# A change to a kernel

A Trainium2 kernel in raw Bass. Each change is traced through the code before it is run; then its result is given, and at the end why.

## The inputs

From the reference program:

~~~python
kernel_name = 'mk_dlrm_tower_d1_rec_r8_a4c6dd'
~~~

The reference program's inputs, by name, type and shape:

~~~text
dense_ctx: float32 [2048, 16]
ids: int32 [2048, 16]
tbl_0: float32 [1000, 16]
tbl_1: float32 [1250, 16]
tbl_2: float32 [125000, 16]
tbl_3: float32 [12500, 16]
tbl_4: float32 [1250, 16]
tbl_5: float32 [1250, 16]
tbl_6: float32 [12500, 16]
tbl_7: float32 [125000, 16]
tbl_8: float32 [12500, 16]
tbl_9: float32 [1000, 16]
tbl_10: float32 [125000, 16]
tbl_11: float32 [12500, 16]
tbl_12: float32 [12500, 16]
tbl_13: float32 [125000, 16]
tbl_14: float32 [125000, 16]
tbl_15: float32 [1000, 16]
r_x0: float32 [2048, 39, 16]
W_top1: float32 [272, 512]
b_top1: float32 [512]
W_top2: float32 [512, 256]
b_top2: float32 [256]
W_top3: float32 [256, 1]
L0_rec_w: float32 [16, 16, 16]
L0_rec_alpha: float32 [624, 16]
L0_rec_hv: float32 [16, 16, 1]
~~~

## The kernel

This version passes the check below.

~~~python
import concourse.bass as bass
from concourse import mybir
from contextlib import ExitStack
F32 = mybir.dt.float32
BF16 = mybir.dt.bfloat16
I32 = mybir.dt.int32
F16 = mybir.dt.float16
ALU = mybir.AluOpType
ACT = mybir.ActivationFunctionType
P = 128
B = 2048
NT, D = 16, 16
NE = NT * D
F, H, K = 39, 16, 16
FPAD = 40
NW = 8
N1, N2 = 512, 256
SUB = 2
W = SUB * P
STEPS = B // W
NSC = 4
NOH = 6
HALF_H = H // 2
XT = FPAD * H // P
NPIECE, NPR = 5, 4
VOCAB = [1000, 1250, 125000, 12500, 1250, 1250, 12500, 125000, 12500, 1000, 125000, 12500, 12500, 125000, 125000, 1000]
DENSE_PAIRS = [(0, 1), (4, 5), (9, 15)]
DENSE = [t for pair in DENSE_PAIRS for t in pair]
NPAIR, NDENSE = len(DENSE_PAIRS), len(DENSE)
GATHERED = [7, 8, 10, 11, 12, 6, 13, 2, 3, 14]
E_WINDOWS = [[6, 13, 2, 3, 14], [7, 8, 10, 11, 12, 6, 13]]
E_WINDOW_OF = [0, 1, 0]
E_COL0 = [GATHERED.index(w[0]) * D for w in E_WINDOWS]
E_ROWS = [len(w) * D for w in E_WINDOWS]
NG = len(GATHERED) * D
VP = 125
CHUNKS = {t: VOCAB[t] // VP for t in DENSE}
CHUNK0 = {t: sum(CHUNKS[v] for v in DENSE[:n]) for n, t in enumerate(DENSE)}
NCH = sum(CHUNKS.values())
NA = 5
WINDOW = [min((NE * f) // F, NE - NW) for f in range(F)]
def meets(tables):
    return [c for c in range(3) if any((WINDOW[f] + i) // D in tables for f in range(16 * c, min(16 * c + 16, F)) for i in range(NW))]
assert sorted(GATHERED + DENSE) == list(range(NT))
assert all(t in E_WINDOWS[E_WINDOW_OF[c]] for t in GATHERED for c in meets([t]))
assert all(GATHERED[c // D:c // D + len(w)] == w for c, w in zip(E_COL0, E_WINDOWS))
OH_TERMS = [(c, n) for c in range(3) for n in range(NPAIR) if c in meets(DENSE_PAIRS[n])]
NOT = len(OH_TERMS)
NOT01 = sum(c < 2 for c, n in OH_TERMS)
assert all(c < 2 for c, n in OH_TERMS[:NOT01])
DENSE_PARTS = [(0, 0), (0, 1), (0, 2), (1, 0), (2, 0), (2, 1), (1, 1), (1, 2)]
LOW = slice(4 * D, 6 * D)
LOW_2 = slice(4 * D, 5 * D)
DB = 512
DENSE_BLOCKS, WEIGHT_BLOCKS = B // DB, N1 // DB
DROWS = (DENSE_BLOCKS + WEIGHT_BLOCKS) * D
DW = B + 2 * N1
C_ID, C_SE, C_BD, C_ROW = 0, P, 4 * P, 4 * P + K
C_DN = C_ROW + NCH
C_END = C_DN + 4
B_SX, B_SO, B_ID = 0, 3 * P, (3 + NOT) * P
B_END = B_ID + P
DG, DD = 4, 4
V_W, V_HV, V_B1 = 0, DD * H, DD * H + DD
V_B2, V_W3 = V_B1 + N1 // P, V_B1 + N1 // P + N2 // P
V_END = V_W3 + N2 // P
OH_ORDER = [(n, t, c) for n, pair in enumerate(DENSE_PAIRS) for c in range(max(CHUNKS[t] for t in pair)) for t in pair if c < CHUNKS[t]]
LAST_OF_PAIR = [max(k for k, o in enumerate(OH_ORDER) if o[0] == n) for n in range(NPAIR)]
X0_AFTER, X1_AFTER = 8, 42
DENSE_LEFT_AFTER, DENSE_LOW_AFTER = 28, 33
X_AHEAD = 3
XB = 32
X_BLOCKS, X_GROUPS = FPAD * H // XB, P // XB
ALPHA_AFTER, C_AFTER = LAST_OF_PAIR[0], LAST_OF_PAIR[1]
FIRST_E_AFTER = NCH - 4
WHOLE = 4
UNITS = [(s, 0, W) for s in range(WHOLE)] + [(s, at, P) for s in range(WHOLE, STEPS) for at in (0, P)]
LAST = len(UNITS) - 1
LAST_UNIT_OF = [max(u for u, unit in enumerate(UNITS) if unit[0] == s) for s in range(STEPS)]
LAST_GATHERS = [[2, 3, 6, 13], [7, 8, 10, 11, 12], [14]]
LAST_ROWS = [4 * D, E_ROWS[1], E_ROWS[0]]
assert sorted(t for tables in LAST_GATHERS for t in tables) == sorted(GATHERED)
assert set(E_WINDOWS[0][:4]) == set(LAST_GATHERS[0]) and all(c > 0 for c in meets([10, 11, 12, 7, 8])) and meets([14]) == [2]
def uses_of(u):
    layer = [("b", u - 1)] if u > 0 else []
    y = [("y", u - 1)] if u > 0 else []
    if u < LAST:
        return [("eT", u)] + layer + [("a0", u)] + y + [("a1", u)]
    if u == LAST:
        return [("e0", u), ("e1", u), ("e2", u)] + layer + [("a0", u), ("a1", u)] + y
    return layer + y
USES = [use for u in range(LAST + 2) for use in uses_of(u)]
def emptied_in(u):
    if u == 0:
        return [("eT", u)]
    a0, a1, b, y = [(name, u - 1) for name in ("a0", "a1", "b", "y")]
    if u < LAST:
        return [a0, a1, ("eT", u), b, y]
    if u == LAST:
        return [("e0", u), a0, a1, ("e1", u), ("e2", u), b]
    return [a0, a1, ("y", LAST - 1), b, y]
def interaction_tower(nc, T, out):
    with ExitStack() as ctx:
        def sb(name, shape, dt=F32):
            return ctx.enter_context(nc.sbuf_tensor(name, shape, dt))
        def sem(name):
            return ctx.enter_context(nc.semaphore(name))
        const = sb("const", [P, C_END])
        ident = const[:, C_ID:C_ID + P]
        sel_e = const[:, C_SE:C_SE + 3 * P].rearrange("p (c r) -> p c r", c=3)
        bd_mask = const[:, C_BD:C_BD + K]
        vocab_row = const[:, C_ROW:C_ROW + NCH]
        pick = const[:, C_DN:C_DN + 4]
        sel_o_sb = sb("sel_o", [P, NOT * P], BF16)
        sel_o = sel_o_sb[:].rearrange("p (t r) -> p t r", t=NOT)
        small = sb("small", [P, NA + NCH, D])
        small_rest = sb("small_rest", [P, NA + NCH, D])
        small_parts = sb("small_parts", [P, NA + NCH, 4, D], BF16)
        idx_flat = sb("idx_flat", [96, NDENSE * B // 96], I32)
        idx_flat16 = sb("idx_flat16", [96, NDENSE * B // 96], F16)
        oh_t = sb("oh_t", [P, NPAIR, B], BF16)
        vectors = sb("vectors", [P, V_END])
        w_t = vectors[:, V_W:V_W + DD * H].rearrange("p (d h) -> p d h", d=DD)
        hv_t = vectors[:, V_HV:V_HV + DD]
        b1 = vectors[:, V_B1:V_B1 + N1 // P]
        b2 = vectors[:, V_B2:V_B2 + N2 // P]
        w3 = vectors[:, V_W3:V_W3 + N2 // P]
        w_diag = sb("w_diag", [P, DD, H * K])
        c_all = sb("c_all", [P, NPIECE, HALF_H, 32])
        sel_e2 = sb("sel_e2", [P, 2, 2, P])
        sel_o2 = sb("sel_o2", [P, NOT01, 2, P], BF16)
        dense_parts = sb("dense_parts", [P, DW], BF16)
        ids = sb("ids", [P, STEPS * SUB, NT], I32)
        e_nat = sb("e_nat", [P, STEPS * SUB, NG])
        e_t = sb("e_t", [P, 3, W])
        x_nat = [sb(f"x_nat{u}", [P, SUB, FPAD * H]) for u in range(2)]
        x_t = [sb(f"x_t{u}", [P, X_BLOCKS, XB, SUB]) for u in range(2)]
        z = sb("z", [P, 2, W])
        h1 = sb("h1", [P, N1 // P, W])
        h2 = sb("h2", [P, N2 // P, W])
        x0_even = sb("x0_even", [P, HALF_H * W])
        x1_even = sb("x1_even", [P, HALF_H * W])
        x2_even = sb("x2_even", [P, HALF_H * W])
        x0_odd = sb("x0_odd", [P, HALF_H * W])
        x1_odd = sb("x1_odd", [P, HALF_H * W])
        x2_odd = sb("x2_odd", [P, HALF_H * W])
        xp = [[x0_even, x0_odd], [x1_even, x1_odd], [x2_even, x2_odd]]
        prod = sb("prod", [P, NPR * HALF_H * W])
        piece = [prod[:, n * HALF_H * W:(n + 1) * HALF_H * W] for n in range(NPR)]
        sel_a_f, al_f = NA * DG * DD * 64 // 2, NPIECE * DD * 64
        sel_a_flat = prod[:, 0:sel_a_f].bitcast(BF16)
        sel_a = sel_a_flat.rearrange("p (m g r) -> p m g r", m=NA, g=DG)
        al = prod[:, sel_a_f:sel_a_f + al_f].rearrange("p (k d r) -> p k d r", k=NPIECE, d=DD)
        dense_f = (NPR - 1) * HALF_H * W
        dense = prod[0:DROWS, dense_f:dense_f + DB]
        dense_rest = prod[0:DROWS, dense_f + DB:dense_f + 2 * DB]
        dense_part = prod[0:DROWS, dense_f + 2 * DB:dense_f + 2 * DB + 3 * DB // 2].bitcast(BF16).rearrange("p (k n) -> p k n", k=3)
        idx2 = [x[:].bitcast(F16).rearrange("p (t b) -> p t b", b=B) for x in (x0_odd, x1_odd, x2_odd)]
        idx = [idx2[n // 2][:, n % 2, :] for n in range(NDENSE)]
        late = sb("late", [P, NOH * B // 2])
        onehot = [late[:, n * B // 2:(n + 1) * B // 2].bitcast(BF16) for n in range(NOH)]
        w1 = late[:, 0:2 * N1].rearrange("p (a n) -> p a n", a=2)
        w2 = late[:, 2 * N1:4 * N1].rearrange("p (c n) -> p c n", c=N1 // P)
        y = sb("y", [1, 2, W])
        bank = [ctx.enter_context(nc.psum_tensor(f"bank{k}", [P, 512], F32)) for k in range(8)]
        e_rep = bank[0:3]
        zp = bank[3]
        sc = bank[4:8]
        AL_BANK = bank[4:7]
        C_BANK = [bank[7][:, 128 * k:128 * k + 128] for k in range(4)] + [bank[4][:, 0:128]]
        ids_in = [sem("ids_in0"), sem("ids_in1")]
        idx_in, idx_cast, idx_out = sem("idx_in"), sem("idx_cast"), sem("idx_out")
        idx_all = [sem(f"idx_all{n}") for n in range(NDENSE)]
        const_in, vectors_in, small_in = sem("const_in"), sem("vectors_in"), sem("small_in")
        sel_o_in, sel_a_in, mlp_in = sem("sel_o_in"), sem("sel_a_in"), sem("mlp_in")
        x_nat_in = [sem(f"x_nat_in{u}") for u in range(2)]
        x_turned = [sem(f"x_turned{u}") for u in range(2)]
        x_t_out = [sem(f"x_t_out{u}") for u in range(2)]
        x_in = [[sem(f"x{c}_in{u}") for u in range(2)] for c in range(3)]
        gathered = [sem(f"gathered{u}") for u in range(LAST)]
        gathered_last = [sem(f"gathered_last{c}") for c in range(3)]
        dense_in, dense_cast, dense_left, dense_low = sem("dense_in"), sem("dense_cast"), sem("dense_left"), sem("dense_low")
        dense_out, dense_ready = sem("dense_out"), sem("dense_ready")
        small_hi, small_left, small_mid, small_lo = (sem(n) for n in ("small_hi", "small_left", "small_mid", "small_lo"))
        zeroed, diag_ready, sel_ready = sem("zeroed"), sem("diag_ready"), sem("sel_ready")
        oh_ready = [sem(f"oh_ready{n}") for n in range(NOH)]
        oh_used = [sem(f"oh_used{n}") for n in range(NOH)]
        oh_kept = sem("oh_kept")
        al_mm, al_ready, c_mm, c_ready = sem("al_mm"), sem("al_ready"), sem("c_mm"), sem("c_ready")
        sc_full = [sem(f"sc_full{k}") for k in range(NSC)]
        sc_free = [sem(f"sc_free{k}") for k in range(NSC)]
        et_ready = sem("et_ready")
        e_full = sem("e_full")
        prod_ready = sem("prod_ready")
        contracted = sem("contracted")
        z_ready = sem("z_ready")
        y_out = [sem("y_out0"), sem("y_out1")]
        def scratch(name, s):
            n = USES.index((name, s))
            return n % NSC, n // NSC
        idx_dram = nc.dram_tensor("idx16", [NDENSE, B], F16, kind="Internal").ap()
        dense_dram = nc.dram_tensor("dense_by_part", [DROWS, 3, DB], BF16, kind="Internal").ap()
        x_dram = nc.dram_tensor("x_by_f", [STEPS, XT * P, W], F32, kind="Internal").ap()
        block = ctx.enter_context(nc.Block())
        @block.sync
        def _(sp):
            ids_rows = T["ids"].rearrange("(g p) t -> p g t", p=P)
            x_rows = T["r_x0"].rearrange("(s p j) f h -> s p j (f h)", p=P, j=SUB)
            def load_x_nat(s):
                if s >= 2:
                    sp.wait_ge(x_turned[s % 2], 4 * (s // 2))
                sp.dma_start(x_nat[s % 2][:, :, 0:F * H], x_rows[s]).then_inc(x_nat_in[s % 2], 16)
            def store_x_t(s):
                sp.wait_ge(x_turned[s % 2], 4 * (s // 2 + 1))
                rows = x_dram[s].rearrange("(b r) (g n) -> g r b n", r=XB, g=X_GROUPS)
                for g in range(X_GROUPS):
                    sp.dma_start(rows[g], x_t[s % 2][XB * g:XB * g + XB].rearrange("p b i j -> p b (i j)")).then_inc(x_t_out[s % 2], 16)
            def load_x(c, s):
                rows, times = (32, 4) if c < 2 else (16, 8)
                src = x_dram[s, 2 * P * c:2 * P * c + rows * HALF_H].rearrange("(r o h) n -> r o (h n)", o=1, h=HALF_H)
                sp.dma_start(xp[c][s % 2][:], src.to_broadcast([rows, times, HALF_H * W])).then_inc(x_in[c][s % 2], 16)
            def load_dense_parts():
                sp.wait_ge(dense_out, 16)
                by_feature = dense_dram.rearrange("(a f) k n -> f k a n", f=D)
                for n, (part, w_part) in enumerate(DENSE_PARTS):
                    rows = dense_parts[D * n:D * n + D]
                    sp.dma_start(rows[:, 0:B].rearrange("f (a n) -> f a n", n=DB), by_feature[:, part, 0:DENSE_BLOCKS]).then_inc(dense_ready, 16)
                    sp.dma_start(rows[:, B:B + N1].rearrange("f (a n) -> f a n", n=DB), by_feature[:, w_part, DENSE_BLOCKS:]).then_inc(dense_ready, 16)
                sp.dma_start(dense_parts[LOW_2, B + N1:].rearrange("f (a n) -> f a n", n=DB), by_feature[:, 2, DENSE_BLOCKS:]).then_inc(dense_ready, 16)
            sp.dma_start(ids[:, 0:SUB], ids_rows[:, 0:SUB]).then_inc(ids_in[0], 16)
            sp.dma_start(small[:], T["alpha_and_tables"]).then_inc(small_in, 16)
            sp.dma_start(const[:], T["const"]).then_inc(const_in, 16)
            sp.dma_start(ids[:, SUB:], ids_rows[:, SUB:]).then_inc(ids_in[1], 16)
            sp.dma_start(vectors[:], T["vectors"]).then_inc(vectors_in, 16)
            sp.wait_ge(idx_out, 16)
            load_x_nat(0)
            for n in range(2, NDENSE):
                sp.dma_start(idx[n], idx_dram[n:n + 1, :].to_broadcast([P, B])).then_inc(idx_all[n], 16)
            sp.dma_start(sel_a_flat, T["sel_a"]).then_inc(sel_a_in, 16)
            sp.dma_start(sel_o_sb[:], T["const_b"][:, B_SO:B_SO + NOT * P]).then_inc(sel_o_in, 16)
            load_x_nat(1)
            for a in range(DENSE_BLOCKS + WEIGHT_BLOCKS):
                sp.dma_start(dense[D * a:D * a + D], T["dense_and_weights"][0:D, DB * a:DB * a + DB]).then_inc(dense_in, 16)
            store_x_t(0)
            load_x_nat(2)
            sp.wait_ge(x_t_out[0], 16 * X_GROUPS)
            for c in range(3):
                load_x(c, 0)
            sp.wait_ge(dense_low, 1)
            sp.dma_start(dense_dram, dense_part).then_inc(dense_out, 16)
            for c in range(2):
                last = LAST_OF_PAIR[c]
                sp.wait_ge(oh_ready[last % NOH], last // NOH + 1)
                if c == 0:
                    store_x_t(1)
                    load_x_nat(3)
                    sp.wait_ge(x_t_out[1], 16 * X_GROUPS)
                load_x(c, 1)
            load_dense_parts()
            last = LAST_OF_PAIR[2]
            sp.wait_ge(oh_ready[last % NOH], last // NOH + 1)
            load_x(2, 1)
            last = NCH - 1
            sp.wait_ge(oh_used[last % NOH], last // NOH + 1)
            sp.dma_start(w1, T["W_top1_z"]).then_inc(mlp_in, 16)
            sp.dma_start(w2, T["W_top2"].rearrange("(c p) n -> p c n", p=P)).then_inc(mlp_in, 16)
            for s in (2, 3):
                store_x_t(s)
                load_x_nat(s + 2)
            for s in range(2, STEPS):
                sp.wait_ge(x_t_out[s % 2], 16 * X_GROUPS * (s // 2 + 1))
                for c in range(3):
                    sp.wait_ge(prod_ready, NPIECE * LAST_UNIT_OF[s - 2] + min(2 * (c + 1), NPIECE))
                    load_x(c, s)
                if s + 2 < STEPS:
                    store_x_t(s + 2)
                    if s + 4 < STEPS:
                        load_x_nat(s + 4)
        @block.gpsimd
        def _(pool):
            def gather(g, t, landed):
                n = GATHERED.index(t)
                nc.gpsimd.indirect_dma_start(
                    e_nat[:, g, n * D:(n + 1) * D], None, T[f"tbl_{t}"],
                    bass.IndirectOffsetOnAxis(ap=ids[:, g, t:t + 1], axis=0)).then_inc(landed, 16)
            last = STEPS * SUB - 1
            for u, (s, at, wd) in enumerate(UNITS[:LAST]):
                if s < 2 and at == 0:
                    pool.wait_ge(ids_in[s], 16)
                for j in range(wd // P):
                    for t in GATHERED:
                        gather(SUB * s + at // P + j, t, gathered[u])
            for c, tables in enumerate(LAST_GATHERS):
                for t in tables:
                    gather(last, t, gathered_last[c])
        @block.scalar
        def _(act):
            act.dma_start(idx_flat[:], T["small_ids"].rearrange("t (a n) -> (t a) n", a=96 // NDENSE)).then_inc(idx_in, 16)
            act.wait_ge(idx_cast, 1)
            act.dma_start(idx_dram.rearrange("t (a n) -> (t a) n", a=96 // NDENSE), idx_flat16[:]).then_inc(idx_out, 16)
            act.wait_ge(small_in, 16)
            act.wait_ge(zeroed, 1)
            nc.scalar.activation(small_parts[:, :, 0, :], small[:], ACT.Copy).then_inc(small_hi, 1)
            act.wait_ge(idx_out, 16)
            for n in range(2):
                act.dma_start(idx[n], idx_dram[n:n + 1, :].to_broadcast([P, B])).then_inc(idx_all[n], 16)
            act.wait_ge(small_left, 1)
            nc.scalar.activation(small_parts[:, :, 1, :], small_rest[:], ACT.Copy).then_inc(small_mid, 1)
            def keep(n, g):
                last = LAST_OF_PAIR[n]
                act.wait_ge(oh_used[last % NOH], last // NOH + 1)
                nc.scalar.activation(oh_t[:, n, g * 512:(g + 1) * 512], bank[g][:], ACT.Copy).then_inc(oh_kept, 1)
            def copy_sel():
                act.wait_ge(const_in, 16)
                act.wait_ge(sel_o_in, 16)
                for l in range(2):
                    for a in range(2):
                        for src, dst, n in ((sel_e[:, 0:2], sel_e2[:], 2), (sel_o[:, 0:NOT01], sel_o2[:], NOT01)):
                            nc.scalar.activation(dst[:, :, l, 64 * a:64 * a + 64].rearrange("p t (f i) -> p t f i", i=4),
                                                 src.rearrange("p t (f l i) -> p t f l i", l=2, i=4)[:, :, :, l, :], ACT.Copy).then_inc(sel_ready, 1)
            def copy_al():
                for c in range(2):
                    act.wait_ge(al_mm, c + 1)
                    src = AL_BANK[c][:].rearrange("p (d f l i) -> p d f l i", d=DD, l=2, i=4)
                    for l in range(2):
                        nc.scalar.activation(al[:, 2 * c + l].rearrange("p d (f i) -> p d f i", i=4), src[:, :, :, l, :], ACT.Copy).then_inc(al_ready, 1)
                act.wait_ge(al_mm, 3)
                nc.scalar.activation(al[:, 4], AL_BANK[2][:, 0:DD * 64].rearrange("p (d r) -> p d r", d=DD), ACT.Copy).then_inc(al_ready, 1)
            def copy_c():
                act.wait_ge(c_mm, NPIECE)
                act.wait_ge(zeroed, 4)
                for first, pieces, src in ((0, 4, bank[7][:, 0:512]), (4, 1, bank[4][:, 0:128])):
                    for a in range(2):
                        rows = slice(64 * a, 64 * a + 64)
                        nc.scalar.activation(c_all[rows, first:first + pieces, :, 16 * a:16 * a + 16],
                                             src[rows].rearrange("p (k q o) -> p k q o", k=pieces, o=K), ACT.Copy).then_inc(c_ready, 1)
            def cast_dense(n):
                if n == 0:
                    act.wait_ge(dense_in, 16 * (DENSE_BLOCKS + WEIGHT_BLOCKS))
                else:
                    act.wait_ge(dense_left, 1)
                nc.scalar.activation(dense_part[:, n], dense if n == 0 else dense_rest, ACT.Copy).then_inc(dense_cast, 1)
            def copy_z(u):
                wd = UNITS[u][2]
                act.wait_ge(contracted, NPIECE * (u + 1))
                nc.scalar.activation(z[:, :, 0:wd], zp[:].rearrange("p (a n) -> p a n", a=2)[:, :, 0:wd], ACT.Copy).then_inc(z_ready, 1)
            def empty(name, s):
                k, before = scratch(name, s)
                src, free = sc[k], sc_free[k]
                act.wait_ge(sc_full[k], before + 1)
                if name == "eT":
                    wd = UNITS[s][2]
                    nc.scalar.activation(e_t[0:E_ROWS[0], 0, 0:wd], src[0:E_ROWS[0], 0:wd], ACT.Copy).then_inc(et_ready, 1)
                    nc.scalar.activation(e_t[0:E_ROWS[1], 1, 0:wd], src[0:E_ROWS[1], W:W + wd], ACT.Copy).then_inc(free, 1)
                elif name[0] == "e":
                    c = int(name[1])
                    nc.scalar.activation(e_t[0:LAST_ROWS[c], c, 0:P], src[0:LAST_ROWS[c], 0:P], ACT.Copy).then_inc(free, 1)
                elif name[0] == "a":
                    m, wd = 2 * int(name[1]), UNITS[s][2]
                    nc.scalar.activation(h1[:, m, 0:wd], src[:, 0:wd], ACT.Relu, bias=b1[:, m:m + 1])
                    nc.scalar.activation(h1[:, m + 1, 0:wd], src[:, W:W + wd], ACT.Relu, bias=b1[:, m + 1:m + 2]).then_inc(free, 1)
                elif name[0] == "b":
                    wd = UNITS[s][2]
                    nc.scalar.activation(h2[:, 0, 0:wd], src[:, 0:wd], ACT.Relu, bias=b2[:, 0:1])
                    nc.scalar.activation(h2[:, 1, 0:wd], src[:, W:W + wd], ACT.Relu, bias=b2[:, 1:2]).then_inc(free, 1)
                else:
                    step, at, wd = UNITS[s]
                    if s >= 2:
                        act.wait_ge(y_out[s % 2], 16 * (s // 2))
                    nc.scalar.activation(y[0:1, s % 2, 0:wd], src[0:1, 0:wd], ACT.Copy).then_inc(free, 1)
                    act.wait_ge(free, before + 1)
                    act.dma_start(out[step * W + at:step * W + at + wd].rearrange("b o -> o b"), y[0:1, s % 2, 0:wd]).then_inc(y_out[s % 2], 16)
            for g in range(4):
                keep(0, g)
            copy_al()
            cast_dense(0)
            cast_dense(1)
            copy_sel()
            for g in range(4):
                keep(1, g)
            copy_c()
            for name, of in emptied_in(0):
                empty(name, of)
            for g in range(4):
                keep(2, g)
            for u in range(1, LAST + 2):
                copy_z(u - 1)
                for name, of in emptied_in(u):
                    empty(name, of)
            for v in range(2):
                act.wait_ge(y_out[v], 16 * ((LAST + 2 - v) // 2))
        @block.vector
        def _(dve):
            nc.vector.memset(small_parts[:, :, 3, :], 0.0).then_inc(zeroed, 1)
            for u in range(2):
                nc.vector.memset(x_nat[u][:, :, F * H:], 0.0).then_inc(zeroed, 1)
            def transpose_x(s):
                u = s % 2
                dve.wait_ge(x_nat_in[u], 16 * (s // 2 + 1))
                if s >= 2:
                    dve.wait_ge(x_t_out[u], 16 * X_GROUPS * (s // 2))
                for j in range(SUB):
                    nc.vector.transpose(x_t[u][:, 0:16, :, j], x_nat[u][:, j, 0:4 * P].rearrange("p (c r a) -> p c a r", c=2, a=2)).then_inc(x_turned[u], 1)
                    nc.vector.transpose(x_t[u][:, 16:, :, j], x_nat[u][:, j, 4 * P:].rearrange("p (r a) -> p a r", a=2)).then_inc(x_turned[u], 1)
            dve.wait_ge(idx_in, 16)
            nc.vector.tensor_copy(idx_flat16[:], idx_flat[:]).then_inc(idx_cast, 1)
            nc.vector.memset(c_all[:], 0.0).then_inc(zeroed, 1)
            dve.wait_ge(small_hi, 1)
            nc.vector.tensor_tensor(small_rest[:], small[:], small_parts[:, :, 0, :], ALU.subtract).then_inc(small_left, 1)
            def small_lowest():
                dve.wait_ge(small_mid, 1)
                nc.vector.tensor_tensor(small_parts[:, :, 2, :], small_rest[:], small_parts[:, :, 1, :], ALU.subtract).then_inc(small_lo, 1)
            def diagonal():
                dve.wait_ge(vectors_in, 16)
                for dd in range(DD):
                    nc.vector.scalar_tensor_tensor(
                        out=w_diag[:, dd].rearrange("p (h k) -> p h k", k=K),
                        in0=w_t[:, dd].rearrange("p (h o) -> p h o", o=1).to_broadcast([P, H, K]), scalar=hv_t[:, dd:dd + 1],
                        in1=bd_mask.rearrange("p (o k) -> p o k", o=1).to_broadcast([P, H, K]), op0=ALU.mult, op1=ALU.mult).then_inc(diag_ready, 1)
            def dense_less(n):
                dve.wait_ge(dense_cast, n + 1)
                if n == 0:
                    nc.vector.tensor_tensor(dense_rest, dense, dense_part[:, 0], ALU.subtract).then_inc(dense_left, 1)
                else:
                    nc.vector.tensor_tensor(dense_part[:, 2], dense_rest, dense_part[:, 1], ALU.subtract).then_inc(dense_low, 1)
            dve.wait_ge(const_in, 16)
            for n, (pair, t, c) in enumerate(OH_ORDER):
                if c == 0:
                    dve.wait_ge(idx_all[DENSE.index(t)], 16)
                if n >= NOH:
                    dve.wait_ge(oh_used[n % NOH], n // NOH)
                row = CHUNK0[t] + c
                nc.vector.tensor_scalar(onehot[n % NOH][0:VP, :], idx[DENSE.index(t)][0:VP, :], vocab_row[0:VP, row:row + 1], None,
                                        ALU.is_equal).then_inc(oh_ready[n % NOH], 1)
                if n == 0:
                    small_lowest()
                if n == X0_AFTER:
                    dve.wait_ge(zeroed, 3)
                    transpose_x(0)
                if n == 20:
                    diagonal()
                if n == DENSE_LEFT_AFTER:
                    dense_less(0)
                if n == DENSE_LOW_AFTER:
                    dense_less(1)
                if n == X1_AFTER:
                    transpose_x(1)
            for u, (s, at, wd) in enumerate(UNITS):
                for c in range(3):
                    dve.wait_ge(x_in[c][s % 2], 16 * (s // 2 + 1))
                    dve.wait_ge(e_full, 3 * u + c + 1)
                    x = xp[c][s % 2][:].rearrange("p (h n) -> p h n", n=W)[:, :, at:at + wd]
                    for l in range(2 if c < 2 else 1):
                        n = NPIECE * u + 2 * c + l
                        if n >= NPR:
                            dve.wait_ge(contracted, n - NPR + 1)
                        if n == NPR - 1:
                            dve.wait_ge(dense_out, 16)
                        e = e_rep[c][:, l * W:l * W + wd].rearrange("p (o n) -> p o n", o=1).to_broadcast([P, HALF_H, wd])
                        nc.vector.tensor_tensor(piece[n % NPR][:, 0:HALF_H * wd].rearrange("p (h n) -> p h n", n=wd), x, e,
                                                ALU.mult).then_inc(prod_ready, 1)
                if u == 0:
                    transpose_x(2)
                if u + X_AHEAD < STEPS:
                    transpose_x(u + X_AHEAD)
        @block.tensor
        def _(pe):
            def fill(name, s):
                k, before = scratch(name, s)
                if before > 0:
                    pe.wait_ge(sc_free[k], before)
                return sc[k], sc_full[k]
            def emptied(name, s):
                k, before = scratch(name, s)
                pe.wait_ge(sc_free[k], before + 1)
            def lookup(n):
                pair, t, c = OH_ORDER[n]
                side = DENSE_PAIRS[pair].index(t)
                pe.wait_ge(oh_ready[n % NOH], n // NOH + 1)
                if pair > 0 and c == 0:
                    pe.wait_ge(oh_kept, 4 * pair)
                parts = small_parts[0:VP, NA + CHUNK0[t] + c].rearrange("p a d -> p (a d)")
                for g in range(4):
                    ins = nc.tensor.matmul(bank[g][64 * side:64 * side + 64, :], parts,
                                           onehot[n % NOH][0:VP, g * 512:(g + 1) * 512], start=c == 0, stop=c == CHUNKS[t] - 1)
                ins.then_inc(oh_used[n % NOH], 1)
            def sum_alpha(m):
                c, half = m // 2, m % 2
                rows = min(P, F * 16 - m * P)
                for g in range(DG):
                    dst = AL_BANK[c][32 * g:32 * g + 32, 0:DD * (P if c < 2 else 64)].rearrange("p (d r) -> p d r", d=DD)
                    for part in range(3):
                        ins = nc.tensor.matmul(dst[:, :, 64 * half:64 * half + 64],
                                               small_parts[0:rows, m, part:part + 2, :].rearrange("p a k -> p (a k)"),
                                               sel_a[0:rows, m, g].rearrange("p (d r) -> p d r", d=DD), start=part == 0, stop=part == 2)
                if half == 1 or m == NA - 1:
                    ins.then_inc(al_mm, 1)
            def sum_c(k):
                for dd in range(DD):
                    by_half = w_diag[:, dd].rearrange("p (q a k) -> p a q k", a=2, k=K)
                    for a in range(2):
                        ins = nc.tensor.matmul(C_BANK[k][64 * a:64 * a + 64, :], al[:, k, dd, :], by_half[:, a], start=dd == 0, stop=dd == DD - 1)
                ins.then_inc(c_mm, 1)
            def transpose_e(u):
                s, at, wd = UNITS[u]
                pe.wait_ge(gathered[u], 16 * len(GATHERED) * (wd // P))
                dst, full = fill("eT", u)
                for w in range(2):
                    for j in range(wd // P):
                        ins = nc.tensor.transpose(dst[0:E_ROWS[w], w * W + j * P:w * W + (j + 1) * P],
                                                  e_nat[:, SUB * s + at // P + j, E_COL0[w]:E_COL0[w] + E_ROWS[w]], ident)
                ins.then_inc(full, 1)
            def transpose_last(c):
                for landed in range(c + 1):
                    pe.wait_ge(gathered_last[landed], 16 * len(LAST_GATHERS[landed]))
                dst, full = fill(f"e{c}", LAST)
                col0 = E_COL0[E_WINDOW_OF[c]]
                nc.tensor.transpose(dst[0:LAST_ROWS[c], 0:P], e_nat[:, STEPS * SUB - 1, col0:col0 + LAST_ROWS[c]], ident).then_inc(full, 1)
            def spread_e(u, c):
                s, at, wd = UNITS[u]
                if u == 0:
                    pe.wait_ge(oh_kept, 4 * (NPAIR - 1) + c + 1)
                else:
                    pe.wait_ge(prod_ready, NPIECE * (u - 1) + min(2 * (c + 1), NPIECE))
                if u == LAST:
                    emptied(f"e{c}", u)
                    rows, window = LAST_ROWS[c], c
                else:
                    if c == 0:
                        pe.wait_ge(et_ready, u + 1)
                    if c == 1:
                        emptied("eT", u)
                    rows, window = E_ROWS[E_WINDOW_OF[c]], E_WINDOW_OF[c]
                for l in range(2 if c < 2 else 1):
                    terms = [(sel_e2[0:rows, c, l, :] if c < 2 else sel_e[0:rows, c, :], e_t[0:rows, window, 0:wd])]
                    terms += [(sel_o2[:, n, l, :] if c < 2 else sel_o[:, n, :], oh_t[:, a, s * W + at:s * W + at + wd])
                              for n, (cc, a) in enumerate(OH_TERMS) if cc == c]
                    for n, (sel, e) in enumerate(terms):
                        ins = nc.tensor.matmul(e_rep[c][:, l * W:l * W + wd], sel, e, start=n == 0, stop=n == len(terms) - 1)
                ins.then_inc(e_full, 1)
            def contract(k, u):
                wd = UNITS[u][2]
                if k == 0 and u == 0:
                    pe.wait_ge(oh_kept, 4 * NPAIR)
                if k == 0 and u > 0:
                    pe.wait_ge(z_ready, u)
                n = NPIECE * u + k
                pe.wait_ge(prod_ready, n + 1)
                for half in range(2):
                    for q in range(4):
                        pair = 4 * half + q
                        ins = nc.tensor.matmul(zp[32 * q:32 * q + 32, half * W:half * W + wd], c_all[:, k, pair, :],
                                               piece[n % NPR][:, pair * wd:(pair + 1) * wd],
                                               start=k == 0 and half == 0, stop=k == NPIECE - 1 and half == 1)
                ins.then_inc(contracted, 1)
            def dense_layer(g, u):
                s, at, wd = UNITS[u]
                dst, full = fill(f"a{g}", u)
                if u == 0:
                    pe.wait_ge(dense_ready, 16 * (2 * len(DENSE_PARTS) + 1))
                b = slice(s * W + at, s * W + at + wd)
                for mm in range(2):
                    part, w_at = slice(mm * W, mm * W + wd), B + (2 * g + mm) * P
                    nc.tensor.matmul(dst[:, part], dense_parts[:, w_at:w_at + P], dense_parts[:, b], start=mm == 0, stop=False)
                    nc.tensor.matmul(dst[:, part], dense_parts[LOW_2, N1 + w_at:N1 + w_at + P], dense_parts[LOW_2, b], start=False, stop=False)
            def first_layer(g, u):
                wd = UNITS[u][2]
                k, before = scratch(f"a{g}", u)
                pe.wait_ge(z_ready, u + 1)
                if u == 0:
                    pe.wait_ge(mlp_in, 32)
                for mm in range(2):
                    cols = slice((2 * g + mm) * P, (2 * g + mm + 1) * P)
                    for a in range(2):
                        ins = nc.tensor.matmul(sc[k][:, mm * W:mm * W + wd], w1[:, a, cols], z[:, a, 0:wd],
                                               start=False, stop=mm == 1 and a == 1)
                ins.then_inc(sc_full[k], 1)
            def second_layer(u):
                wd = UNITS[u][2]
                dst, full = fill("b", u)
                for half in range(2):
                    emptied(f"a{half}", u)
                    for m in range(2):
                        for c in (2 * half, 2 * half + 1):
                            ins = nc.tensor.matmul(dst[:, m * W:m * W + wd], w2[:, c, m * P:(m + 1) * P], h1[:, c, 0:wd],
                                                   start=c == 0 and m == 0, stop=c == N1 // P - 1 and m == 1)
                ins.then_inc(full, 1)
            def third_layer(u):
                wd = UNITS[u][2]
                dst, full = fill("y", u)
                emptied("b", u)
                for c in range(N2 // P):
                    ins = nc.tensor.matmul(dst[0:1, 0:wd], w3[:, c:c + 1], h2[:, c, 0:wd], start=c == 0, stop=c == N2 // P - 1)
                ins.then_inc(full, 1)
            pe.wait_ge(const_in, 16)
            pe.wait_ge(zeroed, 3)
            pe.wait_ge(small_lo, 1)
            for n in range(NCH):
                lookup(n)
                if n == ALPHA_AFTER:
                    pe.wait_ge(sel_a_in, 16)
                    for m in range(NA):
                        sum_alpha(m)
                if n == C_AFTER:
                    pe.wait_ge(diag_ready, DD)
                    pe.wait_ge(al_ready, NPIECE)
                    for k in range(NPIECE):
                        sum_c(k)
                if n == FIRST_E_AFTER:
                    pe.wait_ge(c_ready, 4)
                    transpose_e(0)
            pe.wait_ge(sel_ready, 8)
            def unit(u):
                if u > 0:
                    first_layer(0, u - 1)
                    first_layer(1, u - 1)
                    transpose_e(u)
                spread_e(u, 0)
                spread_e(u, 1)
                if u > 0:
                    second_layer(u - 1)
                contract(0, u)
                dense_layer(0, u)
                contract(1, u)
                spread_e(u, 2)
                contract(2, u)
                contract(3, u)
                if u > 0:
                    third_layer(u - 1)
                contract(4, u)
                dense_layer(1, u)
            for u in range(LAST):
                unit(u)
            transpose_last(0)
            first_layer(0, LAST - 1)
            spread_e(LAST, 0)
            first_layer(1, LAST - 1)
            transpose_last(1)
            contract(0, LAST)
            spread_e(LAST, 1)
            contract(1, LAST)
            transpose_last(2)
            second_layer(LAST - 1)
            contract(2, LAST)
            spread_e(LAST, 2)
            dense_layer(0, LAST)
            contract(3, LAST)
            contract(4, LAST)
            dense_layer(1, LAST)
            first_layer(0, LAST)
            first_layer(1, LAST)
            third_layer(LAST - 1)
            second_layer(LAST)
            third_layer(LAST)
def shape_constants():
    import numpy as np
    con, conb = np.zeros((P, C_END), np.float32), np.zeros((P, B_END), np.float32)
    sel = np.zeros((P, NA, DG, DD, 64), np.float32)
    con[:, C_ID:C_ID + P] = np.eye(P)
    conb[:, B_ID:B_ID + P] = np.eye(P)
    for f in range(F):
        c = f // 16
        for row0 in ([8 * (f - 16 * c)] if c < 2 else [8 * (f - 32), 64 + 8 * (f - 32)]):
            for i in range(NW):
                row, at = row0 + i, WINDOW[f] + i
                t, d = at // D, at % D
                for part in range(3):
                    conb[part * F + f, B_SX + c * P + row] = 1
                if t in DENSE:
                    n = OH_TERMS.index((c, DENSE.index(t) // 2))
                    for part in range(3):
                        conb[64 * (DENSE.index(t) % 2) + D * part + d, B_SO + n * P + row] = 1
                else:
                    rows = E_WINDOWS[E_WINDOW_OF[c]]
                    con[rows.index(t) * D + d, C_SE + c * P + row] = 1
        m, f8 = f // 8, f % 8
        for i in range(NW):
            for j in range(16):
                for d in range(D):
                    if (256 * f + 16 * j + d) // F == WINDOW[f] + i:
                        sel[16 * f8 + j, m, d // DD, d % DD, 8 * f8 + i] = 1
    for g in range(DG):
        for k in range(K):
            con[32 * g + k, C_BD + k] = 1
    for t in DENSE:
        for c in range(CHUNKS[t]):
            con[:VP, C_ROW + CHUNK0[t] + c] = np.arange(VP) * CHUNKS[t] + c
    for n, parts in enumerate(DENSE_PARTS):
        for side, part in enumerate(parts):
            for less in range(part):
                con[D * n:D * n + D, C_DN + 2 * side + less] = -1
    return con, conb.astype(mybir.dt.np(BF16)), sel.reshape(P, -1).astype(mybir.dt.np(BF16))
def laid_out(inputs):
    import numpy as np
    a = {name: np.asarray(v) for name, v in inputs.items()}
    small = np.zeros((P, NA + NCH, D), np.float32)
    alpha = a["L0_rec_alpha"]
    for m in range(NA):
        rows = alpha[m * P:(m + 1) * P]
        small[:len(rows), m] = rows
    for t in DENSE:
        small[:VP, NA + CHUNK0[t]:NA + CHUNK0[t] + CHUNKS[t]] = a[f"tbl_{t}"].reshape(VP, CHUNKS[t], D)
    vectors = np.zeros((P, V_END), np.float32)
    for g in range(DG):
        cols = slice(DD * g, DD * g + DD)
        vectors[32 * g:32 * g + K, V_W:V_W + DD * H] = a["L0_rec_w"][:, :, cols].transpose(0, 2, 1).reshape(K, DD * H)
        vectors[32 * g:32 * g + K, V_HV:V_HV + DD] = a["L0_rec_hv"][:, cols, 0]
    for at, name in ((V_B1, "b_top1"), (V_B2, "b_top2"), (V_W3, "W_top3")):
        cols = a[name].reshape(-1, P).T
        vectors[:, at:at + cols.shape[1]] = cols
    w1 = a["W_top1"][0:NE].reshape(K, 2, H // 2, N1).transpose(2, 0, 1, 3).reshape(P, 2, N1)
    dense_w = np.zeros((P, DW), np.float32)
    for n in range(len(DENSE_PARTS)):
        dense_w[D * n:D * n + D, :B] = a["dense_ctx"].T
        dense_w[D * n:D * n + D, B:B + N1] = a["W_top1"][NE:]
    dense_w[LOW.start:LOW.start + D, B + N1:] = a["W_top1"][NE:]
    return {"alpha_and_tables": small, "vectors": vectors, "W_top1_z": w1, "dense_and_weights": dense_w,
            "small_ids": a["ids"][:, DENSE].T}
def kernel(**inputs):
    import numpy as _np
    import concourse.bacc as _bacc
    from concourse.bass_utils import run_bass_kernel_spmd as _run
    nc = _bacc.Bacc("TRN2", target_bir_lowering=False, num_devices=1)
    arrays, T = {}, {}
    const, const_b, sel_a = shape_constants()
    inputs = {**inputs, **laid_out(inputs), "const": const, "const_b": const_b, "sel_a": sel_a}
    for name in inputs:
        a = _np.ascontiguousarray(inputs[name])
        arrays[f"in_{name}_dram"] = a
        T[name] = nc.dram_tensor(f"in_{name}_dram", a.shape, mybir.dt.from_np(a.dtype), kind="ExternalInput").ap()
    out = nc.dram_tensor("out_0_dram", (B, 1), F32, kind="ExternalOutput").ap()
    interaction_tower(nc, T, out)
    r = _run(nc, [arrays], core_ids=[0])
    return r.results[0]["out_0_dram"]
~~~

## The check

Each version is built for the chip and then run in the instruction-level simulator with its race detector on. The run must end, and the outputs must be finite and agree with the reference within bounds. A version can fail by a data race, a semaphore race, a deadlock, NaN or inf, wrong values, a read of memory that it has not written, or a refusal by the build. The simulator fills memory that was never written with NaN and refuses most reads of bytes that still belong to an earlier tile.

## Change 1, to the kernel above

~~~diff
--- before.py
+++ after.py
@@ -153,8 +153,7 @@
         al = prod[:, sel_a_f:sel_a_f + al_f].rearrange("p (k d r) -> p k d r", k=NPIECE, d=DD)
         dense_f = (NPR - 1) * HALF_H * W
         dense = prod[0:DROWS, dense_f:dense_f + DB]
-        dense_rest = prod[0:DROWS, dense_f + DB:dense_f + 2 * DB]
-        dense_part = prod[0:DROWS, dense_f + 2 * DB:dense_f + 2 * DB + 3 * DB // 2].bitcast(BF16).rearrange("p (k n) -> p k n", k=3)
+        dense_part = prod[0:DROWS, dense_f + DB:dense_f + DB + 3 * DB // 2].bitcast(BF16).rearrange("p (k n) -> p k n", k=3)
         idx2 = [x[:].bitcast(F16).rearrange("p (t b) -> p t b", b=B) for x in (x0_odd, x1_odd, x2_odd)]
         idx = [idx2[n // 2][:, n % 2, :] for n in range(NDENSE)]
         late = sb("late", [P, NOH * B // 2])
@@ -167,6 +166,7 @@
         zp = bank[3]
         sc = bank[4:8]
         AL_BANK = bank[4:7]
+        dense_whole, dense_rest = bank[5][0:DROWS, 0:DB], bank[6][0:DROWS, 0:DB]
         C_BANK = [bank[7][:, 128 * k:128 * k + 128] for k in range(4)] + [bank[4][:, 0:128]]
         ids_in = [sem("ids_in0"), sem("ids_in1")]
         idx_in, idx_cast, idx_out = sem("idx_in"), sem("idx_cast"), sem("idx_out")
@@ -232,7 +232,8 @@
             sp.dma_start(const[:], T["const"]).then_inc(const_in, 16)
             sp.dma_start(ids[:, SUB:], ids_rows[:, SUB:]).then_inc(ids_in[1], 16)
             sp.dma_start(vectors[:], T["vectors"]).then_inc(vectors_in, 16)
-            sp.wait_ge(idx_out, 16)
+            for n in range(2):
+                sp.wait_ge(idx_all[n], 16)
             load_x_nat(0)
             for n in range(2, NDENSE):
                 sp.dma_start(idx[n], idx_dram[n:n + 1, :].to_broadcast([P, B])).then_inc(idx_all[n], 16)
@@ -248,7 +249,8 @@
                 load_x(c, 0)
             sp.wait_ge(dense_low, 1)
             sp.dma_start(dense_dram, dense_part).then_inc(dense_out, 16)
-            for c in range(2):
+            load_dense_parts()
+            for c in range(3):
                 last = LAST_OF_PAIR[c]
                 sp.wait_ge(oh_ready[last % NOH], last // NOH + 1)
                 if c == 0:
@@ -256,10 +258,6 @@
                     load_x_nat(3)
                     sp.wait_ge(x_t_out[1], 16 * X_GROUPS)
                 load_x(c, 1)
-            load_dense_parts()
-            last = LAST_OF_PAIR[2]
-            sp.wait_ge(oh_ready[last % NOH], last // NOH + 1)
-            load_x(2, 1)
             last = NCH - 1
             sp.wait_ge(oh_used[last % NOH], last // NOH + 1)
             sp.dma_start(w1, T["W_top1_z"]).then_inc(mlp_in, 16)
@@ -337,6 +335,7 @@
             def cast_dense(n):
                 if n == 0:
                     act.wait_ge(dense_in, 16 * (DENSE_BLOCKS + WEIGHT_BLOCKS))
+                    nc.scalar.activation(dense_whole, dense, ACT.Copy).then_inc(dense_cast, 1)
                 else:
                     act.wait_ge(dense_left, 1)
                 nc.scalar.activation(dense_part[:, n], dense if n == 0 else dense_rest, ACT.Copy).then_inc(dense_cast, 1)
@@ -407,9 +406,8 @@
             nc.vector.memset(c_all[:], 0.0).then_inc(zeroed, 1)
             dve.wait_ge(small_hi, 1)
             nc.vector.tensor_tensor(small_rest[:], small[:], small_parts[:, :, 0, :], ALU.subtract).then_inc(small_left, 1)
-            def small_lowest():
-                dve.wait_ge(small_mid, 1)
-                nc.vector.tensor_tensor(small_parts[:, :, 2, :], small_rest[:], small_parts[:, :, 1, :], ALU.subtract).then_inc(small_lo, 1)
+            dve.wait_ge(small_mid, 1)
+            nc.vector.tensor_tensor(small_parts[:, :, 2, :], small_rest[:], small_parts[:, :, 1, :], ALU.subtract).then_inc(small_lo, 1)
             def diagonal():
                 dve.wait_ge(vectors_in, 16)
                 for dd in range(DD):
@@ -418,9 +416,9 @@
                         in0=w_t[:, dd].rearrange("p (h o) -> p h o", o=1).to_broadcast([P, H, K]), scalar=hv_t[:, dd:dd + 1],
                         in1=bd_mask.rearrange("p (o k) -> p o k", o=1).to_broadcast([P, H, K]), op0=ALU.mult, op1=ALU.mult).then_inc(diag_ready, 1)
             def dense_less(n):
-                dve.wait_ge(dense_cast, n + 1)
+                dve.wait_ge(dense_cast, n + 2)
                 if n == 0:
-                    nc.vector.tensor_tensor(dense_rest, dense, dense_part[:, 0], ALU.subtract).then_inc(dense_left, 1)
+                    nc.vector.tensor_tensor(dense_rest, dense_whole, dense_part[:, 0], ALU.subtract).then_inc(dense_left, 1)
                 else:
                     nc.vector.tensor_tensor(dense_part[:, 2], dense_rest, dense_part[:, 1], ALU.subtract).then_inc(dense_low, 1)
             dve.wait_ge(const_in, 16)
@@ -432,8 +430,6 @@
                 row = CHUNK0[t] + c
                 nc.vector.tensor_scalar(onehot[n % NOH][0:VP, :], idx[DENSE.index(t)][0:VP, :], vocab_row[0:VP, row:row + 1], None,
                                         ALU.is_equal).then_inc(oh_ready[n % NOH], 1)
-                if n == 0:
-                    small_lowest()
                 if n == X0_AFTER:
                     dve.wait_ge(zeroed, 3)
                     transpose_x(0)
~~~

### Trace

1. The hunks in order.
 - (a) `dense_rest` leaves `prod`; `dense_part` moves to `dense_f + DB`.
 - (b) `dense_whole` and `dense_rest` become views of banks 5 and 6, [DROWS, 512] fp32.
 - (c) SP waits `idx_all[0]` and `idx_all[1]` instead of `idx_out` before `load_x_nat(0)`.
 - (d) `load_dense_parts()` moves ahead of the `load_x(c, 1)` loop, which now runs c = 0..2; the separate c = 2 block goes.
 - (e) ScalarE gains a copy of `dense` into `dense_whole`, incrementing `dense_cast`.
 - (f) VectorE does the lowest-part subtraction before the one-hot loop instead of after n = 0.
 - (g) `dense_less` waits `dense_cast` n + 2 and subtracts from `dense_whole`.
 - (h) The `small_lowest()` call goes.

2. Extents in `prod`. DENSE_BLOCKS = 4 and WEIGHT_BLOCKS = 1, so DROWS = 80. `dense_f` = 3·8·256 = 6144. `dense` takes 6144..6655. `dense_part` takes 768 fp32 words, 6656..7423, read as 1536 bf16 = 3·512. `prod` has 8192 words. `sel_a` takes 0..2559 and `al` 2560..3839. Nothing overlaps, and no SBUF growth occurs.

3. Who holds bank 5 and bank 6 before the new writes? `AL_BANK = bank[4:7]`, so `sum_alpha` writes banks 4, 5, 6 and increments `al_mm` to 1, 2, 3. ScalarE runs `copy_al()` and then `cast_dense(0)`. `act.wait_ge(al_mm, c + 1)` for c = 1 precedes its read of bank 5, and `act.wait_ge(al_mm, 3)` its read of bank 6. The new write of bank 5 sits behind those reads on the same engine; the Trainium skill's PSUM page gives the ScalarE queue as strict FIFO. The reader and writer of bank 5 are both ScalarE, with two activations (the l loop's last and the bank 6 one) and a wait on a TensorE matmul in between. No PE write to bank 5 is left, since `al_mm` 3 comes after all of `sum_alpha`.

4. Does VectorE write bank 6 while ScalarE still reads AL_BANK[2]? `dense_less(0)` waits `dense_cast` ≥ 2. Those increments ride on the `dense_whole` copy and the `dense_part[:, 0]` copy, both behind the bank 6 read on ScalarE. The second increment means both copies have completed. The DVE write follows.

5. Semaphore counts on `dense_cast`. Increments: whole → 1, part 0 → 2, part 1 → 3. Waits: n = 0 needs 2, n = 1 needs 3. Part 1 is issued only after `act.wait_ge(dense_left, 1)`, and that is raised by the subtraction that waited for 2. One engine raises them in order, so no other increment can satisfy either wait.

6. Concurrency within a bank. First trip: ScalarE writes bank 5, then writes SBUF part 0; DVE reads bank 5 and writes bank 6 while ScalarE is blocked on `dense_left`. Then ScalarE reads bank 6 into part 1; DVE reads bank 6 only at `dense_cast` 3. ScalarE next does `copy_sel`, SBUF only, then `keep(1, g)` on banks 0..3. No two engines share bank 5 or 6 here.

7. Could PE touch banks 5 or 6 meanwhile? Chunk counts are 8, 10, 10, 10, 10, 8, so NCH = 56 and LAST_OF_PAIR = 17, 37, 55. Lookups write banks 0..3. `sum_c`, after n = 37, writes bank 7 and `bank[4][:, 0:128]`. `transpose_e(0)`, after n = 52, uses USES index 0, bank 4. The next uses are ("a0", 0) in bank 5 and ("a1", 0) in bank 6, both with `before` = 0, so `fill` waits for nothing. Is that an unguarded overwrite? `dense_layer(0, 0)` then does `pe.wait_ge(dense_ready, 16 * (2 * len(DENSE_PARTS) + 1))`, i.e. 272, before its first matmul. All 17 DMAs behind it are issued after `dense_out` 16, itself after `dense_low`, and `dense_low` is raised by the DVE read of bank 6, which followed both the bank 5 read and ScalarE's bank 6 read. The chain orders every new access before the matmul. The a1 write comes later on PE. This suspicion closes on the `dense_ready` wait.

8. Written bits. The first matmul in bank 5 has `start=mm == 0`, true, with M = 128, which clears the bank in all four quadrants. The mm = 1 matmul then finds clear bits in columns 256..511 and overwrites whatever the dense data left. Bank 6 behaves the same. The PSUM page says VectorE and ScalarE writes leave the bits alone, so no stale sum enters.

9. Operand legality. The ScalarE output to PSUM is fp32, a 4-byte dtype, 512 columns in one bank, partitions 0..79. The first subtraction has inputs bank 5 (PSUM) and `dense_part[:, 0]` (SBUF), output bank 6. The second has bank 6 and `dense_part[:, 1]`, output SBUF bf16. The PSUM page warns that a VectorE instruction may take only one PSUM tensor input; each has exactly one. GpSimd and DMA never address these views: `dense_dram` is stored from `dense_part`, SBUF. Shapes are all [80, 512].

10. Values. The Copy into `dense_whole` is fp32 to fp32 with no rounding to a narrower dtype. Rest = whole − part 0, lowest = rest − part 1, as before. All 80 rows of `dense` are filled by five 16-row loads guarded by `dense_in` 80 = 16·5.

11. Hunk (c). The SP DMAs of `idx[2..5]` read `idx_dram`, which is written by the DMA raising `idx_out`. That wait is gone from SP. ScalarE does `act.wait_ge(idx_out, 16)` before issuing the DMAs that raise `idx_all[0]` and `idx_all[1]`, so SP's wait for 16 on each carries the landing of `idx_dram`. Does it deadlock? ScalarE needs `small_in` (issued by SP before the wait), `zeroed` ≥ 1 (the first DVE memset) and `idx_out`, which needs `idx_cast` on DVE after `idx_in`. None needs later SP work.

12. Hunks (f) and (h). DVE now blocks on `small_mid` before any one-hot. ScalarE raises it after `small_left`, already issued by DVE, and after `idx_out`, which needs nothing from the one-hots. PE still waits `small_lo`, whose producer remains and appears once. `small_rest` and part 1 are covered by the semaphore wait on ScalarE, which itself waited for `small_left`.

13. Hunk (d). `load_dense_parts` waits only for `dense_out`, whose DMA SP has just issued. The loop then waits `oh_ready` for n = 17: slot 5, value 3; n = 37: slot 1, value 7; n = 55: slot 1, value 10. Each matches its increment. `load_x(c, 1)` overwrites `x{c}_odd`, holding `idx` 2c and 2c + 1, the tables of pair c, whose last reader is that one-hot. At c = 0, `store_x_t(1)` waits for `transpose_x(1)` on DVE at n = 42; DVE up to there needs `idx_all`, `oh_used`, the dense waits and loads that SP has already issued. `dense_parts` is its own buffer, first read behind 272.

14. Liveness around the dense block. DVE stops at n = 28 for `dense_cast` 2. ScalarE needs `oh_used` through n = 17, `al_mm` 3 (with `sel_a_in`) and `dense_in`. SP issues the latter two before `store_x_t(0)`. One-hots through 28 are already out. At n = 33 it needs `dense_cast` 3, available after `dense_left`. No cycle forms.

15. Reuse of `prod` piece 3. The DVE waits `dense_out` at n = NPR − 1 = 3. By then the store has read `dense_part`, and ScalarE's reads of `dense`, now two, ended before `dense_cast` 2. The smaller footprint lies inside the same piece.

16. No fault is found. The riskiest new access is ScalarE and VectorE using banks 5 and 6 as scratch ahead of `dense_layer`, whose `fill` waits for nothing. The `dense_ready` wait of 272 closes it, through `dense_out` and `dense_low`. The forecast is a pass, with leftover doubt in how the race detector follows the DMA-carried chain.

Verdict before the run: it passes the check (chance of passing: 93 in 100).

### Result

The version failed with a data race.

~~~text
RaceCondition: Single-core race (core 0)
WRITE(bank5) without proper synchronization with prior op READ(bank5) which is Activation instruction #13, but this WRITE is only synchronized with Activation instructions through #6.
Prior Instruction I-709 : ACT Activation wait:S[al_mm]>=2 out=[dt.float32@prod_set+3072:[[8192, 128], [1, 256]]] in=[dt.float32@bank5_set:[[512, 128], [8, 64], [1, 4]], 0, 1, 0] func=ActivationFunctionType.Copy  update:S[al_ready]++1
Current Instruction I-714 : ACT Activation wait:S[dense_in]>=80 out=[dt.float32@bank5_set:[[512, 80], [1, 512]]] in=[dt.float32@prod_set+6144:[[8192, 80], [1, 512]], 0, 1, 0] func=ActivationFunctionType.Copy  update:S[dense_cast]++1
~~~

## Trying a fix

The current instruction, I-714, is the new copy into `dense_whole`, which writes bank 5 after waiting `dense_in` 80. The prior one, I-709, is `copy_al`'s c = 1, l = 0 copy: its output at 3072 is 2560 + 2·256, and it reads bank 5. Counting ScalarE's four DMA starts, that read is #13, while the write is synchronised only through #6, the `small_mid` copy. `al_mm` proves that TensorE finished, and `dense_in` that the loads landed; neither proves that ScalarE's reads finished. Step 3 took queue order for completion. Hunk (e) set it off. The repair must make the write wait for those reads, whose increments are `al_ready` 3 and 4. Waiting for all NPIECE = 5 also leaves no increment uncounted. VectorE's write to bank 6 already has `dense_cast` 2.

~~~diff
--- before.py
+++ after.py
@@ -336,4 +336,5 @@
                 if n == 0:
                     act.wait_ge(dense_in, 16 * (DENSE_BLOCKS + WEIGHT_BLOCKS))
+                    act.wait_ge(al_ready, NPIECE)
                     nc.scalar.activation(dense_whole, dense, ACT.Copy).then_inc(dense_cast, 1)
                 else:
~~~

The wait covers both reads of bank 5 and the read of bank 6 before the write. `copy_al` raises `al_ready` by 2 + 2 + 1 = 5, all issued earlier on ScalarE and needing only `al_mm` 3, so no cycle forms. VectorE then follows through `dense_cast` 2, and TensorE's later matmuls through `dense_low`, `dense_out` and `dense_ready` 272. A second fault hidden behind this first race is the remaining risk, mainly in that DMA chain; a pass is expected. Chance of passing: 90 in 100.

The patched version passed the check.

The run confirms that waiting for `al_ready` 5 removes the race and that none follows; it was not run on a chip. The order is real, and nothing of the change is given up, except that the bank 5 write cannot overlap the bank 6 copy; a wait for 4 would count both reads of bank 5, but it was not run. This run does not test `dense_cast` 2 alone as the guard of bank 6, since the wait covers that read too. Hunks (c), (d), (f) were not tested alone.

## Why change 1 failed

The rule comes from the message: a compute write over what an earlier compute instruction read needs a covering wait or an explicit drain in between, even on one engine. Before the change, the next writers of banks 5 and 6 were on TensorE, behind `pe.wait_ge(al_ready, NPIECE)`.

The Trainium skill's PSUM page calls ScalarE's queue strict FIFO; its VectorE page measures stale same-engine read-after-write. The write after a read here was not run on a chip.

The trace in hindsight. Step 3 failed: it took strict FIFO for completion. Its two activations in between are counted from the l = 0 copy; the l = 1 copy reads bank 5 too, so only the bank 6 copy separates the last reader from the write.

Step 4 holds and is a different case: there another engine waits, and `dense_cast` 2 is raised by a ScalarE copy that comes after the bank 6 read. The kernel that passed rests on the same kind of order: for the layer uses in `empty`, the increment of `free` rides only on the second of two ScalarE reads of a bank, and TensorE refills the bank after waiting for it.

Step 7 miscounted. The chunks are 8, 10, 10, 10, 8, 8, so NCH = 54, the last one-hot of pair 2 is 53, and `FIRST_E_AFTER` is 50. Step 13's last wait is then slot 5, value 9. The conclusions drawn from these counts stand. Step 16 found no fault, and its leftover doubt was about the DMA chain, not this pair.

To carry over. When a change makes an engine write memory that the same engine has read, as with this PSUM bank, look for an explicit drain between them or a semaphore path from those reads to the write, raised by the reads or by a later compute instruction of that engine; queue order alone does not satisfy this race detector.
